# A change to a kernel

A Trainium2 kernel in raw Bass. Each change is traced through the code before it is run; then its result is given, and at the end why.

## The inputs

The reference program's inputs, by name, type and shape:

~~~text
dense_ctx: float32 [512, 16]
ids: int32 [512, 32]
tbl_0: float32 [1000, 128]
tbl_1: float32 [1250, 128]
tbl_2: float32 [1250, 128]
tbl_3: float32 [125000, 128]
tbl_4: float32 [12500, 128]
tbl_5: float32 [1000, 128]
tbl_6: float32 [12500, 128]
tbl_7: float32 [12500, 128]
tbl_8: float32 [12500, 128]
tbl_9: float32 [12500, 128]
tbl_10: float32 [1250, 128]
tbl_11: float32 [1000, 128]
tbl_12: float32 [1000, 128]
tbl_13: float32 [1000, 128]
tbl_14: float32 [1250, 128]
tbl_15: float32 [12500, 128]
tbl_16: float32 [1250, 128]
tbl_17: float32 [1250, 128]
tbl_18: float32 [1250, 128]
tbl_19: float32 [12500, 128]
tbl_20: float32 [12500, 128]
tbl_21: float32 [1000, 128]
tbl_22: float32 [1000, 128]
tbl_23: float32 [1000, 128]
tbl_24: float32 [1250, 128]
tbl_25: float32 [1250, 128]
tbl_26: float32 [1000, 128]
tbl_27: float32 [1000, 128]
tbl_28: float32 [1000, 128]
tbl_29: float32 [1250, 128]
tbl_30: float32 [1250, 128]
tbl_31: float32 [1250, 128]
W_top1: float32 [512, 512]
b_top1: float32 [512]
W_top2: float32 [512, 256]
b_top2: float32 [256]
W_top3: float32 [256, 1]
~~~

## The kernel

This version passes the check below. Lines that stand in the diff are not repeated here, as marked.

~~~python
import concourse.bass as bass
from concourse import mybir
from contextlib import ExitStack
P = 128
B, F, D = 512, 32, 128
# ... lines 6 to 12 stand in the diff
GF = len(GATHERED)
KR = [-(-ROWS[f] // P) for f in PICKED]
KRMAX = max(KR)
CHUNK0 = [sum(KR[:t]) for t in range(PICK + 1)]
# ... lines 17 to 36 stand in the diff
    with ctx:
        def sb(name, shape, dt):
            return ctx.enter_context(nc.sbuf_tensor(name, shape, dt))
        def pb(name):
            return ctx.enter_context(nc.psum_tensor(name, [P, B], f32))
# ... lines 42 to 67 stand in the diff
        w3 = small_sb[:, N1 + N2:N1 + 2 * N2]
# ... lines 69 to 81 stand in the diff
        weights_in = sem("weights_in")
        rows_in = [sem(f"rows_in{i}") for i in range(ROWS_HELD)]
        stored = sem("stored")
        ident_ready = sem("ident_ready")
        own_rows_made = sem("own_rows_made")
# ... lines 87 to 97 stand in the diff
        emb_ready = sem("emb_ready")
        dots = sem("dots")
        dots_act = sem("dots_act")
        dots_dve = sem("dots_dve")
        dots_stored = [sem(f"dots_stored{r}") for r in range(BLOCKS)]
        pairs_in = [sem(f"pairs_in{r}") for r in range(BLOCKS)]
        h1_done = sem("h1_done")
        h1_act = sem("h1_act")
        h1_dve = sem("h1_dve")
        h2_done = sem("h2_done")
        h2_act = sem("h2_act")
        h2_dve = sem("h2_dve")
        y_done = sem("y_done")
        y_copied = sem("y_copied")
        def width(t):
# ... lines 113 to 135 stand in the diff
                sp.dma_start(table[:, t % TABLES_HELD, 0:width(t)],
# ... lines 137 to 150 stand in the diff
            sp.dma_start(small_sb[:, :], small).then_inc(weights_in, 16)
            for c in (0, 2):
                sp.dma_start(w1_sb[:, c:c + 2, :], w1[:, c:c + 2, :]).then_inc(weights_in, 16)
            sp.dma_start(w2_sb[:, :, :], w2.rearrange("(c p) n -> p c n", p=P)).then_inc(weights_in, 16)
            sp.wait_ge(context_in, 16 * BLOCKS)
            for r in range(BLOCKS):
# ... lines 157 to 164 stand in the diff
                for q in range(4):
                    sp.dma_start(pairs[32 * q:32 * q + 32, r, :, :, :].rearrange("a s c g -> a s (c g)"),
                                 skewed[:, :, 1 + PC * q:1 + PC * (q + 1), :].rearrange("a s c g -> a s (c g)")
                                 ).then_inc(pairs_in[r], 16)
            sp.wait_ge(y_copied, 2)
            sp.dma_start(y.rearrange("b o -> o b"), y_row[:, :]).then_inc(stored, 16)
            sp.wait_ge(stored, 16)
        @block.gpsimd
        def _(pool):
            for i, k in enumerate(STEPS):
                pool.iota(own_row_i[:, i, 0:k], [[1, k]], base=0, channel_multiplier=k).then_inc(own_rows_made, 1)
            pool.memset(ident[:, :], 0.0).then_inc(ident_ready, 1)
            pool.wait_ge(ident_ready, 1)
            pool.affine_select(out=ident[:, :], in_=ident[:, :], compare_op=ALU.not_equal, fill=1.0,
                               base=0, pattern=[[-1, P]], channel_multiplier=1).then_inc(ident_ready, 1)
            pool.wait_ge(row_no_ready, 1)
# ... lines 181 to 188 stand in the diff
                    ).then_inc(rows_in[k % ROWS_HELD], 16)
        @block.vector
        def _(dve):
            def split_low(t, a, b):
                at = t % TABLES_HELD
                dve.tensor_tensor(low[:, at, a:b], table[:, at, a:b], high[:, at, a:b],
                                  ALU.subtract).then_inc(low_ready, 1)
            def make_onehots(t, k0, k1):
                i = STEPS.index(KR[t])
                for k in range(k0, k1):
# ... lines 199 to 208 stand in the diff
            dve.wait_ge(row_ids_in, 16)
            dve.tensor_tensor(row_no[:, :], id_sb[:, 0, :], id_sb[:, 1, :].bitcast(f32), ALU.add).then_inc(row_no_ready, 1)
# ... lines 211 to 219 stand in the diff
                dve.wait_ge(high_ready, parts_made(t))
# ... lines 221 to 241 stand in the diff
                return act.activation(out, in_, ACT.Copy)
            def relu(out, sums, bias, n):
                return act.activation(out, sums, ACT.Relu, bias=bias[:, n:n + 1])
            def split_high(t):
                act.wait_ge(table_in[t], 16)
                if t >= TABLES_HELD:
# ... lines 248 to 421 stand in the diff
    context = np.asarray(inputs["dense_ctx"])[order].T.reshape(CTX, BLOCKS, 4, BLK // 4).transpose(1, 2, 0, 3)
    w_top1 = np.asarray(inputs["W_top1"])
    place = np.zeros((F, F), np.int64)
    iu, ju = np.triu_indices(F, k=1)
    place[iu, ju] = place[ju, iu] = np.arange(len(iu))
    w1 = np.zeros((F, PAIR_K, H1), w_top1.dtype)
    for a in range(F - 1):
        for k in range(PAIR_K):
            i, j = divmod((F + 1) * a + k + 1, F)
            w1[a, k] = w_top1[place[SLOTS[i], SLOTS[j]]]
    w1[F - 1] = w_top1[len(iu):]
    small = np.concatenate([np.asarray(inputs["b_top1"]).reshape(N1, P).T,
                            np.asarray(inputs["b_top2"]).reshape(N2, P).T,
# ... lines 435 to 441 stand in the diff
        "w1": np.ascontiguousarray(w1.reshape(F, 4, PC, H1).transpose(1, 0, 2, 3).reshape(P, PC, H1)),
        "w2": np.asarray(inputs["W_top2"]),
        "small": np.ascontiguousarray(small),
    }
def kernel(**inputs):
    import concourse.bacc as bacc
    from concourse.bass_utils import run_bass_kernel_spmd
    nc = bacc.Bacc("TRN2", target_bir_lowering=False, num_devices=1)
    arrays = layout(inputs)
    aps = [nc.dram_tensor(n, a.shape, mybir.dt.from_np(a.dtype), kind="ExternalInput").ap()
           for n, a in arrays.items()]
    y = nc.dram_tensor("y", (B, 1), mybir.dt.float32, kind="ExternalOutput").ap()
    build(nc, *aps, y)
    return run_bass_kernel_spmd(nc, [arrays], core_ids=[0]).results[0]["y"]
~~~

## The check

Each version is built for the chip and then run in the instruction-level simulator with its race detector on. The run must end, and the outputs must be finite and agree with the reference within bounds. A version can fail by a data race, a semaphore race, a deadlock, NaN or inf, wrong values, a read of memory that it has not written, or a refusal by the build. The simulator fills memory that was never written with NaN and refuses most reads of bytes that still belong to an earlier tile. The race detector takes semaphore waits and drains, with what follows from them, as order. Queue order serves between TensorE's matmuls and transposes, except in the row-tile case below; on another engine it does not order a compute instruction's write after an earlier compute instruction's read, whatever the distance. It also counts as data races, when nothing orders them, two engines on one PSUM bank and 32-partition quadrant, reads included; two matmuls from different row tiles of one tiling mode into one bank and quadrant; and two Pool instructions in which different Q7 cores both read or both write the same 16 partitions, the cores being counted from each operand's start partition. A wait on an engine's compute instruction covers its earlier compute instructions. Most reads of SBUF or PSUM bytes last written under another tensor's name are refused, padding included.

## Change 1, to the kernel above

~~~diff
--- before.py
+++ after.py
@@ -6,7 +6,7 @@
 ROWS = [1000, 1250, 1250, 125000, 12500, 1000, 12500, 12500, 12500, 12500, 1250, 1000, 1000, 1000,
         1250, 12500, 1250, 1250, 1250, 12500, 12500, 1000, 1000, 1000, 1250, 1250, 1000, 1000,
         1000, 1250, 1250, 1250]
-PICK = 16
+PICK = 13
 PICKED = sorted(range(F), key=lambda f: (ROWS[f], f))[:PICK]
 GATHERED = [f for f in range(F) if f not in PICKED]
 SLOTS = GATHERED + PICKED
@@ -17,20 +17,26 @@
 STEPS = sorted(set(KR))
 PIECE = 2
 PIECES0 = KR[0] // PIECE
-TB = 4
-SUB = P // TB
-NB = B // SUB
-TABLES_HELD, IDS_HELD, HOT, ROWS_HELD = 3, 4, 12, 8
-TURN_WITH = [1, 3, 4, 6, 7, 9, 10, 11, 12, 13, 14, 15]
-GRP, BLK, HALF = 64, 128, 256
+BY_ACT = [1 + t % 2 if t else 0 for t in range(PICK)]
+ACT0 = [sum(BY_ACT[:t]) for t in range(PICK + 1)]
+GRP, BLK = 64, 128
 GROUPS, BLOCKS = B // GRP, B // BLK
+TB, SUB = 4, 32
+MORE = GF - 4 * TB
+BANKS = 1 + BLK // SUB
+NB = BLOCKS * BANKS
+TILES = [TB if k % BANKS else MORE for k in range(NB)]
+TILE0 = [sum(TILES[:k]) for k in range(NB + 1)]
+TURNED = PICK - 1
+TABLES_HELD, IDS_HELD, HOT, AWAY, ROWS_HELD = 3, 4, 12, 6, 8
 CTX = 16
 PAIR_K = 16
 PC = F * PAIR_K // P
 H1, H2 = 512, 256
 N1, N2 = H1 // P, H2 // P
+PARTS = [(0, 2), (2, 3), (3, 4)]
 def build(nc, row_ids, pick_ids, tables, picked, context, w1, w2, small, y):
-    f32, f32r, i32, i16 = mybir.dt.float32, mybir.dt.float32r, mybir.dt.int32, mybir.dt.int16
+    f32, f32r, i32 = mybir.dt.float32, mybir.dt.float32r, mybir.dt.int32
     ALU = mybir.AluOpType
     ACT = mybir.ActivationFunctionType
     ctx = ExitStack()
@@ -42,26 +48,30 @@
         def sem(name):
             return ctx.enter_context(nc.semaphore(name))
         ident = sb("ident", [P, P], f32)
-        id_sb = sb("id_sb", [P, 2, NB * TB], i32)
-        row_no = sb("row_no", [P, NB * TB], i32)
+        id_sb = sb("id_sb", [P, 2, TILE0[NB]], i32)
+        row_no = sb("row_no", [P, TILE0[NB]], i32)
         rows = sb("rows", [P, ROWS_HELD, TB, D], f32)
         emb = sb("emb", [P, B, F], f32)
         own_row_i = sb("own_row_i", [P, len(STEPS), KRMAX], i32)
         own_row = sb("own_row", [P, len(STEPS), KRMAX], f32)
         less_row = sb("less_row", [P, len(STEPS), KRMAX], f32)
-        pick_id = sb("pick_id", [P, IDS_HELD, B], i16)
-        table = sb("table", [P, TABLES_HELD, KRMAX * D], f32)
+        pick_id_i = sb("pick_id_i", [PICK, B], i32)
+        pick_id = sb("pick_id", [PICK, B], f32r)
+        select = sb("select", [PICK, PICK], f32r)
+        home = sb("home", [P, 2, 2 * F, BLK // 4], f32)
+        table = home[:, :, :, :].rearrange("p i c g -> p (i c g)")[:, 0:TABLES_HELD * KRMAX * D].rearrange(
+            "p (t n) -> p t n", t=TABLES_HELD)
         high = sb("high", [P, TABLES_HELD, KRMAX * D], f32r)
         low = sb("low", [P, TABLES_HELD, KRMAX * D], f32r)
         onehot = sb("onehot", [P, HOT, B], f32r)
-        away = sb("away", [P, B], f32)
-        dot_sb = sb("dot_sb", [P, 2, F, BLK // 4], f32)
+        away = sb("away", [P, AWAY, B], mybir.dt.float16)
+        dot_sb = home
         pairs = sb("pairs", [P, BLOCKS, 4, PC, BLK // 4], f32)
         w1_sb = sb("w1_sb", [P, PC, H1], f32)
         w2_sb = sb("w2_sb", [P, N1, H2], f32)
         small_sb = sb("small_sb", [P, N1 + 2 * N2], f32)
-        h1 = sb("h1", [P, 2, N1, HALF], f32)
-        h2 = sb("h2", [P, 2, N2, HALF], f32)
+        h1 = sb("h1", [P, N1, B], f32)
+        h2 = sb("h2", [P, N2, B], f32)
         y_row = sb("y_row", [1, B], f32)
         b1 = small_sb[:, 0:N1]
         b2 = small_sb[:, N1:N1 + N2]
@@ -69,13 +79,17 @@
         turn_ps = [pb(f"turn_ps{i}") for i in range(2)]
         dot_ps = [[pb(f"dot_ps{i}{j}") for j in range(2)] for i in range(2)]
         pick_ps = [pb(f"pick_ps{i}") for i in range(2)]
-        h1_ps = [[pick_ps[n // 2][:, HALF * (n % 2):HALF * (n % 2 + 1)] for n in range(N1)],
-                 [dot_ps[0][n // 2][:, HALF * (n % 2):HALF * (n % 2 + 1)] for n in range(N1)]]
-        h2_ps = [[turn_ps[n][:, 0:HALF] for n in range(N2)], [dot_ps[1][n][:, 0:HALF] for n in range(N2)]]
-        y_ps = [pick_ps[0][0:1, 0:HALF], pick_ps[1][0:1, 0:HALF]]
+        id_ps = [dot_ps[i % 2][i // 2] for i in range(IDS_HELD)]
+        h1_ps = [[pick_ps[n // 2][:, 2 * BLK * (n % 2):2 * BLK * (n % 2 + 1)] for n in range(N1)],
+                 [pick_ps[0][:, BLK * n:BLK * (n + 1)] for n in range(N1)],
+                 [bank[:, 0:BLK] for bank in (turn_ps[0], turn_ps[1], dot_ps[0][0], dot_ps[0][1])]]
+        h2_ps = [[pick_ps[1][:, 2 * BLK * n:2 * BLK * (n + 1)] for n in range(N2)],
+                 [pick_ps[0][:, BLK * n:BLK * (n + 1)] for n in range(N2)],
+                 [bank[:, 0:BLK] for bank in (dot_ps[1][0], dot_ps[1][1])]]
+        y_ps = [pick_ps[1][0:1, 0:2 * BLK], pick_ps[1][0:1, 2 * BLK:3 * BLK], pick_ps[0][0:1, 2 * BLK:3 * BLK]]
         dot_out = [nc.dram_tensor(f"dot_out{r}", (4, F * (F + 1), BLK // 4), f32).ap() for r in range(BLOCKS)]
         row_ids_in = sem("row_ids_in")
-        pick_ids_in = [sem(f"pick_ids_in{t}") for t in range(PICK)]
+        pick_ids_in = sem("pick_ids_in")
         piece_in = [sem(f"piece_in{j}") for j in range(PIECES0)]
         table_in = [sem(f"table_in{t}") for t in range(PICK)]
         context_in = sem("context_in")
@@ -87,11 +101,13 @@
         own_row_ready = sem("own_row_ready")
         less_row_ready = sem("less_row_ready")
         row_no_ready = sem("row_no_ready")
+        pick_id_ready = sem("pick_id_ready")
+        spread = sem("spread")
         high_ready = sem("high_ready")
         low_ready = sem("low_ready")
-        onehot_ready = sem("onehot_ready")
+        onehot_dve = sem("onehot_dve")
         away_ready = sem("away_ready")
-        last_onehot_ready = sem("last_onehot_ready")
+        onehot_act = sem("onehot_act")
         picked_done = sem("picked_done")
         pick_emb_ready = sem("pick_emb_ready")
         turned = sem("turned")
@@ -113,23 +129,18 @@
             return KR[t] * D
         def parts_made(t):
             return PIECES0 + t
-        def copy_dots(copy, grp, quads):
-            at = GRP // 4 * (grp % 2)
-            for s in quads:
-                for j in range(2):
-                    in_ = dot_ps[grp % 2][j][32 * s:32 * s + 32, :].rearrange("p (g f) -> p f g", f=2 * F)
-                    last = copy(dot_sb[32 * s:32 * s + 32, grp // 2 % 2, :, at + 8 * j:at + 8 * (j + 1)],
-                                in_[:, F * (s % 2):F * (s % 2) + F, :])
-            return last
+        def by_dve(t):
+            return CHUNK0[t] - ACT0[t]
+        def samples(part):
+            r0, r1 = PARTS[part]
+            return slice(BLK * r0, BLK * r1)
+        def copy_dots(copy, grp, j):
+            at = GRP // 4 * (grp % 2) + GRP // 8 * j
+            return copy(dot_sb[:, grp // 2 % 2, :, at:at + GRP // 8],
+                        dot_ps[grp % 2][j][:, :].rearrange("p (g c) -> p c g", c=2 * F))
         block = ctx.enter_context(nc.Block())
         @block.sync
         def _(sp):
-            def pick_ids_load(t):
-                if t >= IDS_HELD:
-                    sp.wait_ge(onehot_ready, CHUNK0[t - IDS_HELD + 1] - (t - IDS_HELD + 1))
-                    sp.wait_ge(last_onehot_ready, t - IDS_HELD + 1)
-                sp.dma_start(pick_id[:, t % IDS_HELD, :],
-                             pick_ids[t:t + 1, :].broadcast_to([P, B])).then_inc(pick_ids_in[t], 16)
             def table_load(t):
                 if t >= TABLES_HELD:
                     sp.wait_ge(low_ready, parts_made(t - TABLES_HELD))
@@ -137,14 +148,12 @@
                              picked[P * CHUNK0[t]:P * CHUNK0[t + 1], :].rearrange("(p k) d -> p (k d)", k=KR[t])
                              ).then_inc(table_in[t], 16)
             sp.dma_start(id_sb[:, :, :], row_ids).then_inc(row_ids_in, 16)
+            sp.dma_start(pick_id_i[:, :], pick_ids).then_inc(pick_ids_in, 16)
             first = picked[0:P * KR[0], :].rearrange("(p k) d -> p (k d)", k=KR[0])
             n = PIECE * D
             for j in range(PIECES0):
                 sp.dma_start(table[:, 0, n * j:n * (j + 1)], first[:, n * j:n * (j + 1)]).then_inc(piece_in[j], 16)
-                if j == 0:
-                    pick_ids_load(0)
             for t in range(1, PICK):
-                pick_ids_load(t)
                 table_load(t)
             for r in range(BLOCKS):
                 sp.dma_start(dot_out[r][:, F * F:F * F + CTX, :], context[r]).then_inc(context_in, 16)
@@ -157,8 +166,8 @@
                 sp.wait_ge(dots_act, 2 * r + 2)
                 sp.wait_ge(dots_dve, 2 * r + 2)
                 for s in range(4):
-                    sp.dma_start(dot_out[r][s, 0:F * F, :].rearrange("(a j) g -> a (j g)", j=F),
-                                 dot_sb[32 * s:32 * s + 32, r % 2, :, :].rearrange("p j g -> p (j g)")
+                    sp.dma_start(dot_out[r][s, 0:F * F, :].rearrange("(a j) g -> a j g", j=F),
+                                 dot_sb[32 * s:32 * s + 32, r % 2, F * (s % 2):F * (s % 2) + F, :]
                                  ).then_inc(dots_stored[r], 16)
                 sp.wait_ge(dots_stored[r], 64)
                 skewed = dot_out[r].rearrange("s (a x) g -> a s x g", x=F + 1)
@@ -181,8 +190,8 @@
             for k in range(NB):
                 if k >= ROWS_HELD:
                     pool.wait_ge(turned, k - ROWS_HELD + 1)
-                for i in range(TB):
-                    c = k * TB + i
+                for i in range(TILES[k]):
+                    c = TILE0[k] + i
                     pool.indirect_dma_start(
                         rows[:, k % ROWS_HELD, i, :], None, tables,
                         bass.IndirectOffsetOnAxis(ap=row_no[:, c:c + 1], axis=0)
@@ -199,10 +208,15 @@
                     c = CHUNK0[t] + k
                     if c >= HOT:
                         dve.wait_ge(picked_done, c - HOT + 1)
-                    dve.tensor_scalar(onehot[:, c % HOT, :], pick_id[:, t % IDS_HELD, :], own_row[:, i, k:k + 1],
-                                      None, ALU.is_equal).then_inc(onehot_ready, 1)
+                    dve.tensor_scalar(onehot[:, c % HOT, :], id_ps[t % IDS_HELD][:, :], own_row[:, i, k:k + 1],
+                                      None, ALU.is_equal).then_inc(onehot_dve, 1)
             def relu(out, sums, bias, n):
                 return dve.tensor_scalar(out, sums, bias[:, n:n + 1], 0.0, ALU.add, ALU.max)
+            def dots_out(grp):
+                dve.wait_ge(dots, 2 * grp + 2)
+                if grp >= 4:
+                    dve.wait_ge(dots_stored[grp // 2 - 2], 64)
+                copy_dots(dve.tensor_copy, grp, 1).then_inc(dots_dve, 1)
             dve.wait_ge(own_rows_made, len(STEPS))
             for i, k in enumerate(STEPS):
                 dve.tensor_copy(own_row[:, i, 0:k], own_row_i[:, i, 0:k]).then_inc(own_row_ready, 1)
@@ -211,9 +225,9 @@
             dve.wait_ge(own_row_ready, len(STEPS))
             for i, k in enumerate(STEPS):
                 dve.tensor_scalar(less_row[:, i, 0:k], own_row[:, i, 0:k], -1.0, None, ALU.mult).then_inc(less_row_ready, 1)
-            dve.wait_ge(pick_ids_in[0], 16)
+            dve.wait_ge(spread, 1)
             for j in range(PIECES0):
-                make_onehots(0, PIECE * j, min(PIECE * (j + 1), KR[0] - 1))
+                make_onehots(0, PIECE * j, min(PIECE * (j + 1), KR[0] - BY_ACT[0]))
                 dve.wait_ge(high_ready, j + 1)
                 split_low(0, PIECE * D * j, PIECE * D * (j + 1))
             for t in range(1, PICK):
@@ -221,21 +235,25 @@
                 if t >= TABLES_HELD:
                     dve.wait_ge(picked_done, CHUNK0[t - TABLES_HELD + 1])
                 split_low(t, 0, width(t))
-                dve.wait_ge(pick_ids_in[t], 16)
-                make_onehots(t, 0, KR[t] - 1)
-            for grp in range(GROUPS):
-                dve.wait_ge(dots, grp + 1)
-                if grp >= 4:
-                    dve.wait_ge(dots_stored[grp // 2 - 2], 64)
-                copy_dots(dve.tensor_copy, grp, (2, 3)).then_inc(dots_dve, 1)
-            for v in range(2):
-                dve.wait_ge(h1_done, 2 * v + 1)
-                for n in (0, 1):
-                    last = relu(h1[:, v, n, :], h1_ps[v][n], b1, n)
-                last.then_inc(h1_dve, 1)
-            for v in range(2):
-                dve.wait_ge(h2_done, 2 * v + 2)
-                relu(h2[:, v, 1, :], h2_ps[v][1], b2, 1).then_inc(h2_dve, 1)
+                dve.wait_ge(spread, t + 1)
+                dve.wait_ge(away_ready, ACT0[t + 1])
+                make_onehots(t, 0, KR[t] - BY_ACT[t])
+            for grp in range(GROUPS - 1):
+                dots_out(grp)
+            dve.wait_ge(h1_done, 1)
+            for n in (0, 1):
+                last = relu(h1[:, n, samples(0)], h1_ps[0][n], b1, n)
+            last.then_inc(h1_dve, 1)
+            dots_out(GROUPS - 1)
+            dve.wait_ge(h1_done, 3)
+            for n in range(N1):
+                last = relu(h1[:, n, samples(1)], h1_ps[1][n], b1, n)
+            last.then_inc(h1_dve, 1)
+            for n in (1, 3):
+                dve.wait_ge(h1_done, 4 + n)
+                relu(h1[:, n, samples(2)], h1_ps[2][n], b1, n).then_inc(h1_dve, 1)
+            dve.wait_ge(h2_done, 4)
+            relu(h2[:, 1, samples(2)], h2_ps[2][1], b2, 1).then_inc(h2_dve, 1)
         @block.scalar
         def _(act):
             def copy(out, in_):
@@ -248,174 +266,247 @@
                     act.wait_ge(picked_done, CHUNK0[t - TABLES_HELD + 1])
                 at = t % TABLES_HELD
                 copy(high[:, at, 0:width(t)], table[:, at, 0:width(t)]).then_inc(high_ready, 1)
-            def make_last_onehot(t):
-                i, k, c = STEPS.index(KR[t]), KR[t] - 1, CHUNK0[t + 1] - 1
-                act.wait_ge(pick_ids_in[t], 16)
-                if t == 0:
-                    act.wait_ge(less_row_ready, len(STEPS))
-                else:
-                    act.wait_ge(last_onehot_ready, t)
-                act.activation(away[:, :], pick_id[:, t % IDS_HELD, :], ACT.Abs,
-                               bias=less_row[:, i, k:k + 1]).then_inc(away_ready, 1)
-                act.wait_ge(away_ready, t + 1)
-                if c >= HOT:
-                    act.wait_ge(picked_done, c - HOT + 1)
-                act.activation(onehot[:, c % HOT, :], away[:, :], ACT.Relu, bias=1.0, scale=-1.0
-                               ).then_inc(last_onehot_ready, 1)
+            def make_away(t):
+                i, first = STEPS.index(KR[t]), KR[t] - BY_ACT[t]
+                act.wait_ge(spread, t + 1)
+                for k in range(first, KR[t]):
+                    m = ACT0[t] + k - first
+                    if m >= AWAY:
+                        act.wait_ge(onehot_act, m - AWAY + 1)
+                    act.activation(away[:, m % AWAY, :], id_ps[t % IDS_HELD][:, :], ACT.Abs,
+                                   bias=less_row[:, i, k:k + 1]).then_inc(away_ready, 1)
+            def make_onehots(t):
+                for m in range(ACT0[t], ACT0[t + 1]):
+                    c = CHUNK0[t + 1] - ACT0[t + 1] + m
+                    act.wait_ge(away_ready, m + 1)
+                    if c >= HOT:
+                        act.wait_ge(picked_done, c - HOT + 1)
+                    act.activation(onehot[:, c % HOT, :], away[:, m % AWAY, :], ACT.Relu, bias=1.0, scale=-1.0
+                                   ).then_inc(onehot_act, 1)
             def pick_out(t):
                 act.wait_ge(picked_done, CHUNK0[t + 1])
                 copy(emb[:, :, GF + t], pick_ps[t % 2][:, :]).then_inc(pick_emb_ready, 1)
             def emb_out(k):
                 act.wait_ge(turned, k + 1)
-                out = emb[:, SUB * k:SUB * (k + 1), 0:GF].rearrange("p b (i f) -> p i b f", i=TB)
-                copy(out, turn_ps[k % 2][:, :].rearrange("p (i b f) -> p i b f", i=TB, f=GF // TB)).then_inc(emb_ready, 1)
+                r, u = divmod(k, BANKS)
+                if u == 0:
+                    out = emb[:, BLK * r:BLK * (r + 1), 4 * TB:GF].rearrange("p b f -> p f b")
+                    in_ = turn_ps[k % 2][:, 0:MORE * P].rearrange("p (f b) -> p f b", f=MORE)
+                else:
+                    b0 = BLK * r + SUB * (u - 1)
+                    out = emb[:, b0:b0 + SUB, 0:4 * TB].rearrange("p b (i f) -> p i b f", i=TB)
+                    in_ = turn_ps[k % 2][:, :].rearrange("p (i b f) -> p i b f", i=TB, f=4)
+                copy(out, in_).then_inc(emb_ready, 1)
             def dots_out(grp):
-                act.wait_ge(dots, grp + 1)
+                act.wait_ge(dots, 2 * grp + 1)
                 if grp >= 4:
                     act.wait_ge(dots_stored[grp // 2 - 2], 64)
-                copy_dots(copy, grp, (0, 1)).then_inc(dots_act, 1)
-            def y_out(v):
-                act.wait_ge(y_done, v + 1)
-                out = y_row[:, HALF * v:HALF * (v + 1)].rearrange("p (r g s) -> p r s g", r=2, s=4)
-                copy(out, y_ps[v].rearrange("p (r s g) -> p r s g", r=2, s=4)).then_inc(y_copied, 1)
+                copy_dots(copy, grp, 0).then_inc(dots_act, 1)
+            act.wait_ge(ident_ready, 2)
+            copy(select[:, :], ident[0:PICK, 0:PICK]).then_inc(pick_id_ready, 1)
+            act.wait_ge(pick_ids_in, 16)
+            copy(pick_id[:, :], pick_id_i[:, :]).then_inc(pick_id_ready, 1)
             for j in range(PIECES0):
                 act.wait_ge(piece_in[j], 16)
                 n = PIECE * D
                 copy(high[:, 0, n * j:n * (j + 1)], table[:, 0, n * j:n * (j + 1)]).then_inc(high_ready, 1)
-            make_last_onehot(0)
+            act.wait_ge(less_row_ready, len(STEPS))
+            make_away(1)
             split_high(1)
+            make_away(2)
             split_high(2)
             for t in range(PICK):
+                if t + 1 < PICK:
+                    make_onehots(t + 1)
                 pick_out(t)
-                if t + 1 < PICK:
-                    make_last_onehot(t + 1)
-                if t in TURN_WITH:
-                    emb_out(TURN_WITH.index(t))
+                if t:
+                    emb_out(t - 1)
                 if t + 3 < PICK:
+                    make_away(t + 3)
                     split_high(t + 3)
             dots_out(0)
+            emb_out(TURNED)
             dots_out(1)
+            emb_out(TURNED + 1)
             dots_out(2)
-            emb_out(12)
+            emb_out(TURNED + 2)
             dots_out(3)
-            emb_out(13)
+            for k in range(TURNED + 3, NB - 2):
+                emb_out(k)
             dots_out(4)
-            emb_out(14)
             dots_out(5)
-            emb_out(15)
             dots_out(6)
+            act.wait_ge(h1_done, 2)
+            for n in (2, 3):
+                last = relu(h1[:, n, samples(0)], h1_ps[0][n], b1, n)
+            last.then_inc(h1_act, 1)
+            emb_out(NB - 2)
+            emb_out(NB - 1)
             dots_out(7)
-            for v in range(2):
-                act.wait_ge(h1_done, 2 * v + 2)
-                for n in (2, 3):
-                    last = relu(h1[:, v, n, :], h1_ps[v][n], b1, n)
-                last.then_inc(h1_act, 1)
             act.wait_ge(h2_done, 1)
-            relu(h2[:, 0, 0, :], h2_ps[0][0], b2, 0).then_inc(h2_act, 1)
-            y_out(0)
+            for n in range(N2):
+                last = relu(h2[:, n, samples(0)], h2_ps[0][n], b2, n)
+            last.then_inc(h2_act, 1)
+            for n in (0, 2):
+                act.wait_ge(h1_done, 4 + n)
+                relu(h1[:, n, samples(2)], h1_ps[2][n], b1, n).then_inc(h1_act, 1)
+            act.wait_ge(h2_done, 2)
+            for n in range(N2):
+                last = relu(h2[:, n, samples(1)], h2_ps[1][n], b2, n)
+            last.then_inc(h2_act, 1)
             act.wait_ge(h2_done, 3)
-            relu(h2[:, 1, 0, :], h2_ps[1][0], b2, 0).then_inc(h2_act, 1)
-            y_out(1)
+            relu(h2[:, 0, samples(2)], h2_ps[2][0], b2, 0).then_inc(h2_act, 1)
+            act.wait_ge(y_done, 1)
+            copy(y_row[:, 0:3 * BLK].rearrange("p (r g s) -> p r s g", r=3, s=4),
+                 pick_ps[1][0:1, 0:3 * BLK].rearrange("p (r s g) -> p r s g", r=3, s=4)).then_inc(y_copied, 1)
+            act.wait_ge(y_done, 2)
+            copy(y_row[:, 3 * BLK:B].rearrange("p (g s) -> p s g", s=4),
+                 y_ps[2].rearrange("p (s g) -> p s g", s=4)).then_inc(y_copied, 1)
         @block.tensor
         def _(pe):
+            def spread_ids(t):
+                pe.matmul(id_ps[t % IDS_HELD][:, :], select[:, t:t + 1].broadcast_to([PICK, P]), pick_id[:, :],
+                          start=True, stop=True).then_inc(spread, 1)
             def pick(t):
                 if t >= 2:
                     pe.wait_ge(pick_emb_ready, t - 1)
                 if t:
                     pe.wait_ge(low_ready, parts_made(t))
                 at, out = t % TABLES_HELD, pick_ps[t % 2][:, :]
+                own = KR[t] - BY_ACT[t]
                 for k in range(KR[t]):
                     c = CHUNK0[t] + k
                     if t == 0 and k % PIECE == 0:
                         pe.wait_ge(low_ready, k // PIECE + 1)
-                    if k < KR[t] - 1:
-                        pe.wait_ge(onehot_ready, c + 1 - t)
+                    if k < own:
+                        pe.wait_ge(onehot_dve, by_dve(t) + k + 1)
                     else:
-                        pe.wait_ge(last_onehot_ready, t + 1)
+                        pe.wait_ge(onehot_act, ACT0[t] + k - own + 1)
                     pe.matmul(out, high[:, at, D * k:D * (k + 1)], onehot[:, c % HOT, :],
                               start=(k == 0), stop=False)
                     pe.matmul(out, low[:, at, D * k:D * (k + 1)], onehot[:, c % HOT, :],
                               start=False, stop=(k == KR[t] - 1)).then_inc(picked_done, 1)
             def turn(k):
-                pe.wait_ge(rows_in[k % ROWS_HELD], 16 * TB * (k // ROWS_HELD + 1))
+                pe.wait_ge(rows_in[k % ROWS_HELD], 16 * sum(TILES[k % ROWS_HELD:k + 1:ROWS_HELD]))
                 if k >= 2:
                     pe.wait_ge(emb_ready, k - 1)
-                for i in range(TB):
+                for i in range(TILES[k]):
                     last = pe.transpose(turn_ps[k % 2][:, i * P:(i + 1) * P], rows[:, k % ROWS_HELD, i, :], ident[:, :])
                 last.then_inc(turned, 1)
-            def dot(grp):
-                pe.wait_ge(emb_ready, 2 * grp + 2)
+            def dot(grp, j):
+                r, half = divmod(2 * grp + j, BANKS - 1)
+                pe.wait_ge(emb_ready, BANKS * r + half + 2)
                 if grp >= 2:
-                    pe.wait_ge(dots_act, grp - 1)
-                    pe.wait_ge(dots_dve, grp - 1)
-                for i in range(GRP // 2):
+                    if j == 0:
+                        pe.wait_ge(dots_act, grp - 1)
+                    else:
+                        pe.wait_ge(dots_dve, grp - 1)
+                for i in range(GRP // 4):
                     g, h = divmod(i, 2)
-                    b = GRP * grp + 2 * i
+                    b = GRP * grp + GRP // 2 * j + 2 * i
                     e = emb[:, b:b + 2, :].rearrange("p b f -> p (b f)")
-                    out = dot_ps[grp % 2][g // 8][64 * h:64 * h + 64, 64 * (g % 8):64 * (g % 8) + 64]
+                    out = dot_ps[grp % 2][j][64 * h:64 * h + 64, 64 * g:64 * g + 64]
                     last = pe.matmul(out, e, e, start=True, stop=True, tile_position=(0, 64 * h))
                 last.then_inc(dots, 1)
-            def layer1(v):
-                pe.wait_ge(pairs_in[2 * v], 64)
-                pe.wait_ge(pairs_in[2 * v + 1], 64)
-                for n in range(N1):
-                    for c in range(PC):
-                        last = pe.matmul(h1_ps[v][n], w1_sb[:, c, n * P:(n + 1) * P],
-                                         pairs[:, 2 * v:2 * v + 2, :, c, :],
-                                         start=(c == 0), stop=(c == PC - 1))
-                    if n % 2:
-                        last.then_inc(h1_done, 1)
-            def layer2(v):
-                pe.wait_ge(h1_dve, v + 1)
-                pe.wait_ge(h1_act, v + 1)
-                for n in range(N2):
-                    for c in range(N1):
-                        last = pe.matmul(h2_ps[v][n], w2_sb[:, c, n * P:(n + 1) * P], h1[:, v, c, :],
-                                         start=(c == 0), stop=(c == N1 - 1))
-                    last.then_inc(h2_done, 1)
-            def layer3(v):
-                pe.wait_ge(h2_act, v + 1)
-                pe.matmul(y_ps[v], w3[:, 0:1], h2[:, v, 0, :], start=True, stop=False)
-                pe.wait_ge(h2_dve, v + 1)
-                pe.matmul(y_ps[v], w3[:, 1:2], h2[:, v, 1, :], start=False, stop=True).then_inc(y_done, 1)
+            def dot_group(grp):
+                dot(grp, 0)
+                dot(grp, 1)
+            def sum1(part, n):
+                r0, r1 = PARTS[part]
+                for c in range(PC):
+                    last = pe.matmul(h1_ps[part][n], w1_sb[:, c, n * P:(n + 1) * P], pairs[:, r0:r1, :, c, :],
+                                     start=(c == 0), stop=(c == PC - 1))
+                return last
+            def sum2(part, n, c):
+                return pe.matmul(h2_ps[part][n], w2_sb[:, c, n * P:(n + 1) * P], h1[:, c, samples(part)],
+                                 start=(c == 0), stop=(c == N1 - 1))
+            def sum3(part):
+                for c in range(N2):
+                    last = pe.matmul(y_ps[part], w3[:, c:c + 1], h2[:, c, samples(part)],
+                                     start=(c == 0), stop=(c == N2 - 1))
+                return last
             pe.wait_ge(ident_ready, 2)
+            pe.wait_ge(pick_id_ready, 2)
+            for t in range(IDS_HELD):
+                spread_ids(t)
             for t in range(PICK):
                 pick(t)
-                if t in TURN_WITH:
-                    turn(TURN_WITH.index(t))
+                if t + IDS_HELD < PICK:
+                    spread_ids(t + IDS_HELD)
+                if t:
+                    turn(t - 1)
             pe.wait_ge(pick_emb_ready, PICK)
-            dot(0)
-            dot(1)
-            dot(2)
-            turn(12)
-            dot(3)
-            turn(13)
-            dot(4)
-            turn(14)
-            dot(5)
-            turn(15)
-            dot(6)
-            dot(7)
+            dot_group(0)
+            turn(TURNED)
+            dot_group(1)
+            turn(TURNED + 1)
+            dot_group(2)
+            turn(TURNED + 2)
+            dot_group(3)
+            for k in range(TURNED + 3, NB - 2):
+                turn(k)
+            dot_group(4)
+            dot_group(5)
+            dot_group(6)
             pe.wait_ge(weights_in, 64)
-            pe.wait_ge(dots_dve, 7)
-            pe.wait_ge(dots_act, 7)
-            layer1(0)
-            layer1(1)
+            pe.wait_ge(pairs_in[0], 64)
+            pe.wait_ge(pairs_in[1], 64)
+            sum1(0, 0)
+            sum1(0, 1).then_inc(h1_done, 1)
+            sum1(0, 2)
+            sum1(0, 3).then_inc(h1_done, 1)
+            turn(NB - 2)
+            dot(7, 0)
+            turn(NB - 1)
+            dot(7, 1)
+            pe.wait_ge(h1_dve, 1)
+            pe.wait_ge(h1_act, 1)
+            pe.wait_ge(pairs_in[2], 64)
+            for n in range(N1):
+                last = sum1(1, n)
+            last.then_inc(h1_done, 1)
+            for n in range(N2):
+                for c in range(N1):
+                    last = sum2(0, n, c)
+            last.then_inc(h2_done, 1)
+            pe.wait_ge(pairs_in[3], 64)
             pe.wait_ge(emb_ready, NB)
-            layer2(0)
             pe.wait_ge(dots_dve, GROUPS)
             pe.wait_ge(dots_act, GROUPS)
-            layer2(1)
-            layer3(0)
-            layer3(1)
+            for n in range(N1):
+                sum1(2, n).then_inc(h1_done, 1)
+            pe.wait_ge(h1_dve, 2)
+            for n in range(N2):
+                for c in range(N1):
+                    last = sum2(1, n, c)
+            last.then_inc(h2_done, 1)
+            for c in range(N1):
+                if c % 2:
+                    pe.wait_ge(h1_dve, 3 + c // 2)
+                else:
+                    pe.wait_ge(h1_act, 2 + c // 2)
+                for n in range(N2):
+                    last = sum2(2, n, c)
+                    if c == N1 - 1:
+                        last.then_inc(h2_done, 1)
+            pe.wait_ge(h2_act, 2)
+            sum3(0)
+            sum3(1).then_inc(y_done, 1)
+            pe.wait_ge(h2_act, 3)
+            pe.wait_ge(h2_dve, 1)
+            sum3(2).then_inc(y_done, 1)
 def layout(inputs):
     import numpy as np
     ids = np.asarray(inputs["ids"])
     tbl = [np.asarray(inputs[f"tbl_{f}"]) for f in range(F)]
     start = np.cumsum([0] + [ROWS[f] for f in GATHERED])[:GF].astype(np.float32)
     def by_gather(a):
-        a = a.reshape(NB, SUB, TB, GF // TB).transpose(0, 2, 1, 3)
-        return np.ascontiguousarray(a.reshape(NB * TB, P).T)
+        tiles = []
+        for r in range(BLOCKS):
+            of = a[BLK * r:BLK * (r + 1)]
+            tiles += [of[:, f] for f in range(4 * TB, GF)]
+            tiles += [of[SUB * u:SUB * (u + 1), 4 * i:4 * i + 4].reshape(P) for u in range(BLK // SUB) for i in range(TB)]
+        return np.stack(tiles, axis=1)
     starts = by_gather(np.broadcast_to(start, (B, GF)))
     row_ids = np.stack([by_gather(ids[:, GATHERED]), starts.view(ids.dtype)], axis=1)
     order = np.arange(B).reshape(BLOCKS, BLK // 4, 4).transpose(0, 2, 1).reshape(B)
@@ -435,7 +526,7 @@
                             np.asarray(inputs["W_top3"]).reshape(N2, P).T], axis=1)
     return {
         "row_ids": np.ascontiguousarray(row_ids),
-        "pick_ids": np.ascontiguousarray(np.ascontiguousarray(ids[:, PICKED].T).view(np.int16)[:, ::2]),
+        "pick_ids": np.ascontiguousarray(ids[:, PICKED].T),
         "tables": np.concatenate([tbl[f] for f in GATHERED]),
         "picked": np.concatenate([np.pad(tbl[f], ((0, P * k - ROWS[f]), (0, 0))) for f, k in zip(PICKED, KR)]),
         "context": np.ascontiguousarray(context),
~~~

### Trace

1. Hunks in order.
- `PICK` 13: eleven tables of 1000 rows (`KR` 8), two of 1250 (`KR` 10); `CHUNK0` 0, 8, …, 88, 98, 108; `GF` 19.
- Constants: `BY_ACT` 0,2,1,2,…,1; `ACT0` 0,0,2,3,5,…,17,18; `MORE` 3, `NB` 20, `TILE0[NB]` 76, `TURNED` 12.
- SBUF: new `pick_id_i`, `pick_id`, `select`; `home` holds `table` and `dot_sb`; fp16 `away` with 6 slots; `h1`, `h2` reshaped.
- PSUM: `id_ps` on the four `dot_ps` banks; `h1_ps`, `h2_ps`, `y_ps` in three parts.
- Semaphores: one `pick_ids_in`; `pick_id_ready`, `spread`, `onehot_dve`, `onehot_act`.
- `copy_dots` takes one whole bank; `pick_ids_load` goes, with its slot waits.
- Store of dots slices `F*(s%2)`; gathers use `TILES`.
- DVE, ACT, PE streams reordered.
- `by_gather` and int32 `pick_ids`.

2. Space per partition: emb 65536, onehot 24576, high and low 30720, rows 16384, home 16384, pairs, w1, h1 8192 each, away 6144, w2, h2 4096 each, pick_id pair 4096, y_row 2048, the rest about 1750. Total about 200400 bytes, 12 KiB under the roughly 208 KiB that the Trainium skill's "SBUF — State Buffer" gives as usable. `table` needs 3840 of `home`'s 4096 elements.

3. New operands. `select` is written after `ident_ready` 2, `pick_id` after `pick_ids_in` 16; PE waits `pick_id_ready` 2. `spread_ids` contracts 13 partitions from partition 0, M=128, N=512, one bank, always row tile 0. On a step-0 float32r stationary operand the Trainium skill does not say; this stays open as a build risk. It does not give float32r's mantissa either; ids below 1250 need 11 significant bits. `away` holds integers up to 1279, exact in fp16.

4. Do ACT and DVE meet on an `id_ps` bank? The Trainium skill's "PSUM — Partial Sum Buffer" counts read against read as a collision. `dve.wait_ge(away_ready, ACT0[t + 1])` precedes `make_onehots(t, …)`: 2 for t=1, 5 for t=3, 18 for t=12, each the last `make_away(t)` read. Table 0 has no ACT read. Both wait `spread` t+1.

5. Does `spread_ids(t+4)` overwrite a bank still read? It follows `pick(t)`, which waited `onehot_dve` up to `by_dve(t)+own` (8 at t=0, 14 at t=1) and `onehot_act` up to `ACT0[t+1]`; each ACT one-hot waited `away_ready` m+1. This replaces the removed `pick_ids_load` waits. The same waits through `pick(12)` free all four banks for `dot_group(0)`.

6. Slots and liveness in the pick loop. ACT chunks: t=1 gives c=14, 15 with `picked_done` 3, 4, met inside `pick(0)`; t=12 gives c=107, wait 96, met by DVE chunks 88..95 of `pick(11)`, which needs `pick_emb_ready` 10, already issued. DVE t=12 covers c=98..106, last wait 95. `make_away(t+3)` waits `onehot_act` at most `ACT0[t+4]-6`, while `ACT0[t+2]` are issued, three more than needed; that wait guards slot m%6. Its `spread` t+4 comes after `pick(t-1)`. No cycle forms.

7. `home` reuse. Is `table` still read when dots land? ACT `dots_out(0)` waits `dots` 1, raised after `pick(12)` waited `low_ready` 16. `split_low(12)` followed `high_ready` 16, so ACT's own `split_high(12)` read and the table DMA are covered by that chain. DVE waits `dots` 2. One tensor name serves both views.

8. Turns. Slot 0 waits 48, 112, 176 for k=0, 8, 16; slot 2 waits 64, 112, 176; these equal the gathers issued. Pool waits `turned` k-7 before refilling; k=19 needs 12. `turn(k)` waits `emb_ready` k-1, freeing `turn_ps[k%2]`. At u=0 three transposes write columns 0:384 and `emb_out` reads exactly those. `by_gather` puts features 16..18 first, then (b, f) tiles giving feature 4i+f, matching both rearranges.

9. Dots. `emb_ready` waits run 2,3,4,5, 7,8,9,10, 12,…,15, 17,…,20, each covering the block's u=0 copy and the 32 samples read. Bank j=0 is ACT's (`dots` 2grp+1), j=1 DVE's (2grp+2); reuse waits `dots_act` or `dots_dve` grp-1. Sixteen matmuls fill each bank wholly, so the full-bank copy reads written data. ACT writes g columns 0:8 or 16:24, DVE 8:16 or 24:32: disjoint elements. `dots_stored[grp//2-2]` guards slot reuse. Quadrant s, columns `F*(s%2)` select sample 4g+s as before. `dot(7,0)` needs `emb_out(18)`, which ACT issues after `h1_done` 2, raised earlier on PE; `turn(17)` needs `emb_out(15)`, after `dots_out(3)`, also reachable.

10. Top layers by bank.
- Part 0, layer 1: `pick_ps[0]` then `[1]`, free after `pick_emb_ready` 13; DVE reads [0] at `h1_done` 1, ACT reads [1] at 2.
- `sum1(1, n)` into [0] and `sum2(0, …)` into [1] follow `h1_dve` 1 and `h1_act` 1. DVE reads [0] at `h1_done` 3, ACT reads [1] at `h2_done` 1.
- `sum1(2, n)` follows `emb_ready` 20 and both dots counts 8; `h1_done` 4..7 match `4 + n`, four separate banks.
- `sum2(1, …)` into [0] follows `h1_dve` 2; ACT reads at `h2_done` 2.
- `sum2(2, n, c)` waits `h1_act` 2, `h1_dve` 3, `h1_act` 3, `h1_dve` 4 for c=0..3, the producers of those `h1` rows. Its two open groups sit in different banks; all shared-bank groups finish before the next start flag.
- `sum3(0)`, `sum3(1)` write [1] columns 0:384 after `h2_act` 2; `sum3(2)` writes [0] after `h2_act` 3 and `h2_dve` 1. The copies wait `y_done` 1 and 2; `y_copied` reaches 2.

11. Tail liveness. `pairs_in[2]` needs dots counts 6, `pairs_in[3]` needs 8. ACT's `dots_out(7)` precedes its `h2_done` 1 wait; DVE raises `h1_dve` 1 before `dots_out(7)` and waits `h1_done` 3 after it. PE meets each count in order. Columns run (r, s, g) and both `y_row` rearranges place sample 128r+4g+s.

12. Weighing. No unordered access, wrong count or cycle appeared. The riskiest new access is the three-engine use of `id_ps`, closed by `dve.wait_ge(away_ready, ACT0[t + 1])` and the one-hot waits in `pick`; next is `home`, closed by the `low_ready` to `dots` chain. What remains possible is a build refusal of the broadcast float32r operand or the int32 to float32r copy, then rounded ids. The forecast is a pass.

Verdict before the run: it passes the check (chance of passing: 73 in 100).

### Result

The version passed the check. It also gave the right result on a Trainium2 chip.

## Why change 1 passed

A near version failed with a data race:

~~~text
PsumBankConflict: PSUM bank conflict (core 0): Activation READ(dot_ps00) and the earlier DVE READ(dot_ps00) both use PSUM bank 2, partitions 0-31, and nothing orders them: the earlier instruction is DVE instruction #13 and engine Activation is only synchronized with DVE instructions through #5.
[cut]
~~~

From that version to this one (the hunks that bear on the fault; 3 others are left out):

~~~diff
--- before.py
+++ after.py
@@ -18,5 +18,5 @@
 PIECE = 2
 PIECES0 = KR[0] // PIECE
-BY_ACT = [1 + t % 2 for t in range(PICK)]
+BY_ACT = [1 + t % 2 if t else 0 for t in range(PICK)]
 ACT0 = [sum(BY_ACT[:t]) for t in range(PICK + 1)]
 GRP, BLK = 64, 128
@@ -237,4 +237,5 @@
                 split_low(t, 0, width(t))
                 dve.wait_ge(spread, t + 1)
+                dve.wait_ge(away_ready, ACT0[t + 1])
                 make_onehots(t, 0, KR[t] - BY_ACT[t])
             for grp in range(GROUPS - 1):
@@ -266,19 +267,20 @@
                 at = t % TABLES_HELD
                 copy(high[:, at, 0:width(t)], table[:, at, 0:width(t)]).then_inc(high_ready, 1)
-            def make_onehots(t):
+            def make_away(t):
                 i, first = STEPS.index(KR[t]), KR[t] - BY_ACT[t]
                 act.wait_ge(spread, t + 1)
-                for j in range(BY_ACT[t]):
-                    k, m = first + j, ACT0[t] + j
-                    if m >= 2:
-                        act.wait_ge(onehot_act, m - 1)
-                    act.activation(away[:, m % 2, :], id_ps[t % IDS_HELD][:, :], ACT.Abs,
+                for k in range(first, KR[t]):
+                    m = ACT0[t] + k - first
+                    if m >= AWAY:
+                        act.wait_ge(onehot_act, m - AWAY + 1)
+                    act.activation(away[:, m % AWAY, :], id_ps[t % IDS_HELD][:, :], ACT.Abs,
                                    bias=less_row[:, i, k:k + 1]).then_inc(away_ready, 1)
-                for j in range(BY_ACT[t]):
-                    c, m = CHUNK0[t] + first + j, ACT0[t] + j
+            def make_onehots(t):
+                for m in range(ACT0[t], ACT0[t + 1]):
+                    c = CHUNK0[t + 1] - ACT0[t + 1] + m
                     act.wait_ge(away_ready, m + 1)
                     if c >= HOT:
                         act.wait_ge(picked_done, c - HOT + 1)
-                    act.activation(onehot[:, c % HOT, :], away[:, m % 2, :], ACT.Relu, bias=1.0, scale=-1.0
+                    act.activation(onehot[:, c % HOT, :], away[:, m % AWAY, :], ACT.Relu, bias=1.0, scale=-1.0
                                    ).then_inc(onehot_act, 1)
             def pick_out(t):
@@ -310,6 +312,7 @@
                 copy(high[:, 0, n * j:n * (j + 1)], table[:, 0, n * j:n * (j + 1)]).then_inc(high_ready, 1)
             act.wait_ge(less_row_ready, len(STEPS))
-            make_onehots(0)
+            make_away(1)
             split_high(1)
+            make_away(2)
             split_high(2)
             for t in range(PICK):
~~~

The change moves the picked ids into PSUM: `id_ps` lies on the four `dot_ps` banks, and both DVE (`make_onehots`, `is_equal`) and ACT (the `Abs` in `make_away`) read a whole bank. The deciding rule is in the check and in the Trainium skill's "PSUM — Partial Sum Buffer": two engines on one bank and quadrant collide, reads included, with wrong data on trn2.

Two lines keep the readers apart. `dve.wait_ge(away_ready, ACT0[t + 1])` holds DVE until every `Abs` read of table t has finished: 2 at t=1, 5 at t=3, 18 at t=12. `BY_ACT = [1 + t % 2 if t else 0 …]` gives ACT no chunk of table 0, so DVE's first loop, which follows `spread` 1 and has no `away_ready` wait, has `dot_ps00` to itself. `make_away(1)` and `make_away(2)` start on `id_ps[1]` and `id_ps[2]`.

The near version had `BY_ACT[0]` 1 and ACT's `make_onehots(0)`. Both engines read `id_ps[0]`, which is `dot_ps[0][0]`, after the same `spread` 1. That is the message's Activation READ and DVE READ of `dot_ps00`. ACT was synchronized only through DVE #5, likely the `less_row_ready` wait. The later tables also lacked the `away_ready` wait; the printed message names only the collision on `dot_ps00`.

The trace in hindsight. Step 4 decided it: it asked whether ACT and DVE meet on an `id_ps` bank, and closed with the `away_ready` wait (2, 5, 18) and "Table 0 has no ACT read", the two differences from the near version that order the readers. The open doubts of steps 3 and 12 are settled for these inputs: the step-0 float32r `select` operand and the int32 to float32r copy built, and the ids came out right on the chip too. Step 7's `high_ready` chain rests on the printed `dve.wait_ge(high_ready, parts_made(t))`, which is 16 at t=12.

To carry over. When data that two engines read moves from SBUF into a PSUM bank, check each trip, the peeled first one included, for a semaphore that puts one engine's reads after the other's; waiting on the same producer does not separate them.
